# Four-layer transformer forward pass with attention, expert and ternary feed-forward phases

A Trainium2 kernel in raw Bass, and a series of changes to it. Each change is traced through the code, then its result is given.

The kernel takes four blocks of 512 tokens through nine phases, each ending in a residual sum (`post_sum`), a norm (`post_norm`) and, except in the last, a transpose (`xt`). Each attention layer is cut into 16 units, one per block and group of four heads, and `sequence` runs the tensor, scalar and vector engines through the same unit order. In one unit the tensor engine scores the unit two ahead, sums values into `bank[4 + g % 2]`, and transposes row maxima (`shift_t`) and outputs (`o_t`) through `bank[7]`; the scalar engine copies banks out, and the vector engine reduces maxima and normalises outputs into `AO`. `ao_t` transposes `AO` once per block for the output projection. Semaphores that only count upward order the engines, most waits naming a count built from a unit or block number.

## The inputs

The reference program's inputs, by name, type and shape:

~~~text
L0_attn_x: float32 [4, 512, 128]
L0_attn_time_decay: float32 [128, 1]
L0_attn_time_first: float32 [128, 1]
L0_attn_time_mix: float32 [1, 1, 128]
L0_attn_Wk: float32 [128, 128]
L0_attn_Wv: float32 [128, 128]
L0_attn_Wr: float32 [128, 128]
L0_attn_Wo: float32 [128, 128]
L0_ffn_W: float32 [8, 128, 128]
L0_ffn_b: float32 [8, 128]
L0_ffn_logits: float32 [8]
L0_ffn_u: float32 [8]
L1_attn_Wq: float32 [8, 8]
L1_attn_Wk: float32 [8, 8]
L1_attn_Wv: float32 [8, 8]
L1_attn_W_out: float32 [128, 128]
L1_attn_b_out: float32 [128]
L1_ffn_gate_w: float32 [8, 128]
L1_ffn_gate_b: float32 [8]
L1_ffn_w1: float32 [8, 128, 176]
L1_ffn_b1: float32 [8, 176]
L1_ffn_w3: float32 [8, 128, 176]
L1_ffn_b3: float32 [8, 176]
L1_ffn_w2: float32 [8, 176, 128]
L1_ffn_b2: float32 [8, 128]
L1_ffn_sw1: float32 [128, 176]
L1_ffn_sb1: float32 [176]
L1_ffn_sw3: float32 [128, 176]
L1_ffn_sb3: float32 [176]
L1_ffn_sw2: float32 [176, 128]
L1_ffn_sb2: float32 [128]
L2_attn_wq: float32 [128, 128]
L2_attn_wk: float32 [128, 128]
L2_attn_wv: float32 [128, 128]
L2_attn_wo: float32 [128, 128]
L2_ffn_ln1_w: float32 [128]
L2_ffn_ln2_w: float32 [128]
L2_ffn_wqkv: float32 [192, 128]
L2_ffn_wo: float32 [128, 128]
L2_ffn_gate_w: float32 [8, 128]
L2_ffn_w13: float32 [8, 512, 128]
L2_ffn_w2: float32 [8, 128, 256]
L3_attn_Wq: float32 [128, 128]
L3_attn_bq: float32 [128]
L3_attn_Wk: float32 [128, 32]
L3_attn_bk: float32 [32]
L3_attn_Wv: float32 [128, 32]
L3_attn_bv: float32 [32]
L3_attn_Wo: float32 [128, 128]
L3_attn_bo: float32 [128]
L3_attn_slopes: float32 [16]
L3_ffn_ln1_g: float32 [128]
L3_ffn_ln1_b: float32 [128]
L3_ffn_w1: float32 [512, 128]
L3_ffn_b1: float32 [512]
L3_ffn_ln2_g: float32 [512]
L3_ffn_ln2_b: float32 [512]
L3_ffn_w2: float32 [128, 512]
L3_ffn_b2: float32 [128]
~~~

## The kernel

This version passes the check below. Parts that the changes do not touch are left out, as marked.

~~~python
from contextlib import ExitStack
import numpy as np
import concourse.bass as bass
from concourse import mybir
F32 = mybir.dt.float32
BF16 = mybir.dt.bfloat16
ALU = mybir.AluOpType
ACT = mybir.ActivationFunctionType
AX_X = mybir.AxisListType.X
AX_XY = mybir.AxisListType.XY
P = 128
NB = 4
T = 512
NT = T // P
H = 16
HD = P // H
GH = 4
NG = H // GH
PARTS = 3
STACK = HD * PARTS * PARTS
ALIBI = 2 * PARTS
ROWS_SHIFT = P - PARTS
VW = 32
E = 8
NGATE = 9
MASKED = -1.0e30
LN_EPS = 1e-5
(L0_MIX, L0_LINEAR, L1_ATTN, L1_MOE, L2_ATTN, L2_GQA, L2_MOE, L3_ATTN, L3_FFN) = range(9)
LAST = L3_FFN
NORMS = {L0_MIX: ("ln",), L0_LINEAR: ("ln",), L1_ATTN: ("ln",), L1_MOE: ("ln",), L2_ATTN: ("ln", "rms"),
         L2_GQA: ("rms",), L2_MOE: ("ln",), L3_ATTN: ("ln", "ln"), L3_FFN: ("ln",)}
NORM_BASE = [sum(NB * len(NORMS[q]) for q in range(p)) for p in range(9)]
LAYERS = [
# ... lines 34 to 38 left out
PREP_USES = [5 if c["rope"] is not None else 3 for c in LAYERS]
PREP_BASE = [sum(NB * n for n in PREP_USES[:i]) for i in range(4)]
UNITS = NB * NG
MOE_CHUNKS = {L1_MOE: 13, L2_MOE: 16}
MOE_BASE = {L1_MOE: 0, L2_MOE: NB * 13}
# ... lines 44 to 50 left out
W_TOTAL = _at
# ... lines 52 to 56 left out
C_TOTAL = _at
# ... lines 58 to 62 left out
R_TOTAL = _at
def post_index(p, b):
    return b * 2 + p if p <= L0_LINEAR else b + NB * p
def norm_index(p, b):
    return b * 2 + p if p <= L0_LINEAR else b * len(NORMS[p]) + NORM_BASE[p]
def for_blocks(eng, body):
    body(0)
    with eng.Fori(1, NB) as b:
        body(b)
def at_least(eng, sem, count):
    if isinstance(count, int) and count <= 0:
        return
    eng.wait_ge(sem, count)
def build(nc, d):
    ctx = ExitStack()
    with ctx:
        def sb(name, shape, dt=F32):
            return ctx.enter_context(nc.sbuf_tensor(name, shape, dt))
        def sem(name):
            return ctx.enter_context(nc.semaphore(name))
        bank = [ctx.enter_context(nc.psum_tensor(f"bank{i}", [P, T], F32)) for i in range(8)]
        X = sb("X", [P, NB * T])
        X1buf = sb("X1", [P, NB * (T + 1)])
        X1 = X1buf[:, 0:NB * T]
        XTP = X1buf[:, :].rearrange("p (b t) -> p b t", b=NB)
        XT = sb("XT", [P, NB * T])
        XTS = sb("XTS", [P, T])
        WC = sb("WC", [P, W_TOTAL])
        CC = sb("CC", [P, C_TOTAL])
        RC = sb("RC", [P, R_TOTAL])
# ... lines 93 to 96 left out
        WSEL = sb("WSEL", [P, P])
        BSEL = sb("BSEL", [P, P])
# ... lines 99 to 103 left out
        SEL = sb("SEL", [P, 16, P], BF16)
        RWT = sb("RWT", [P, NB * T], BF16)
        RW9 = sb("RW9", [NGATE, NB * T])
        RWB = sb("RWB", [NGATE, T])
        FW1 = sb("FW1", [P, T])
        FW2 = sb("FW2", [P, 4, P])
        QS = sb("QS", [P, H, T], BF16)
        KS = sb("KS", [P, H, T], BF16)
        PQ = sb("PQ", [P, PARTS, T], BF16)
        PK = sb("PK", [P, PARTS, T], BF16)
        QF = sb("QF", [P, T])
        KF = sb("KF", [P, T])
        RA = sb("RA", [P, 2, T])
        SA = sb("RB", [P, 2, T + 1])
        RB = SA[:, :, 0:T]
        W0 = RA[:, :, :].rearrange("p a (n d) -> p (a n) d", d=P)
        VST = sb("VST", [P, NT, P])
        VA = sb("VA", [P, NT, H, VW])
        PT = [sb(f"PT{i}", [P, GH, T]) for i in range(2)]
        M = [sb(f"M{i}", [P, NT * GH]) for i in range(2)]
        MR = sb("MR", [P, NT * GH])
        MS = [sb(f"MS{i}", [P, NT, PARTS, GH], BF16) for i in range(2)]
        MSB = [sb(f"MSB{i}", [PARTS * GH, T], BF16) for i in range(2)]
        OT = sb("OT", [P, T])
        OR = sb("OR", [P, NT * GH])
        AO = sb("AO", [P, NT, P])
        AOT = sb("AOT", [P, T])
# ... lines 131 to 134 left out
        YB = sb("YB", [P, NT, P])
        N1 = sb("N1", [P, NT, P])
        N2 = sb("N2", [P, NT, P])
        ST = sb("ST", [P, NT, 6])
        MV = sb("MV", [P, NT, 2])
        MS2 = sb("MS2", [P, NT])
        VE = sb("VE", [P, NT])
        RSTD = sb("RSTD", [P, NT])
# ... lines 143 to 145 left out
        GL = sb("GL", [P, NB * NT, E])
        GE = sb("GE", [P, NB * NT, E])
        GB = sb("GB", [P, NB * NT, E])
        GR = sb("GR", [P, NB * NT, E])
        GO = sb("GO", [P, NB * NT, E])
        GM = sb("GM", [P, NB * NT])
        GW = sb("GW", [P, NB * NT, NGATE])
        GWR = sb("GWR", [P, NB * NT, NGATE])
        GWP = sb("GWP", [P, NB * NT, PARTS, NGATE], BF16)
# ... lines 155 to 161 left out
        SG, KV, RWKV = (PT[1][:, i, :] for i in range(3))
        cols0 = sb("cols0", [P, 4])
        HG = PT[0]
        HT2 = PT[1]
        FST = sb("FST", [P, NT, 6])
# ... lines 167 to 192 left out
        scr_q = nc.dram_tensor("scr_q", [H * STACK * T], BF16, kind="Internal").ap().tensor
        scr_k = nc.dram_tensor("scr_k", [H * STACK * T], BF16, kind="Internal").ap().tensor
        def wc(name):
            return WC[:, W_COLS[name][0]:W_COLS[name][1]]
        def cc(name, i=0, rows=P):
            return CC[0:rows, C_COLS[name][0] + i:C_COLS[name][0] + i + 1]
        def rc(name):
            return RC[:, R_COLS[name][0]:R_COLS[name][1]]
        def blk(t, b):
            return t[:, b * T:(b + 1) * T] if isinstance(b, int) else t[:, bass.ds(b * T, T)]
        def tiles(ap, n=NT):
            return ap.rearrange("p (a b) -> p a b", a=n)
        Y = bank[6]
        block = ctx.enter_context(nc.Block())
        NEXT_BIAS = {L0_MIX: lambda: BSEL[:, :], L0_LINEAR: lambda: rc("b_out"), L2_MOE: lambda: rc("bo"),
                     L3_ATTN: lambda: rc("f_b2")}
        def attn_weights(L):
            return [(WQKV1[:, 0, :], None, WQKV1[:, 1, :], None, WQKV1[:, 2, :], wc("l1_out")),
                    (wc("l2_q"), wc("l2_qs"), wc("l2_k"), wc("l2_ks"), wc("l2_v"), wc("l2_o")),
                    (wc("g_q"), wc("g_qs"), wc("g_k"), wc("g_ks"), wc("g_v"), wc("g_o")),
                    (wc("l3_q"), None, wc("l3_k"), None, wc("l3_v"), wc("l3_o"))][L]
        def prep_uses(L):
            return ["q", "qs", "k", "ks", "v"] if LAYERS[L]["rope"] is not None else ["q", "k", "v"]
        def prep_places(L):
            if LAYERS[L]["rope"] is not None:
                return {(0, 0): 0, (0, 2): 1, (1, 0): 2, (1, 2): 3, (2, 0): 4}
            return {(0, 0): 0, (0, 2): 1, (2, 0): 2}
        def U(L, b, g):
            return (b + NB * L) * NG + g
        def half(L, b, g):
            return (b + NB * L) * 2 + g // 2
        def sequence(L, unit, Fori):
            unit(0, 0, ahead=(0, 2))
            with Fori(0, NB - 1) as b:
                unit(b, 1, ahead=(b, 3), prep=b + 1)
                unit(b, 2, ahead=(b + 1, 0))
                unit(b, 3, ahead=(b + 1, 1))
                unit(b + 1, 0, ahead=(b + 1, 2), end=b)
            unit(NB - 1, 1, ahead=(NB - 1, 3))
            unit(NB - 1, 2)
            unit(NB - 1, 3)
        def q_from(L, t):
            return t * P if LAYERS[L]["causal"] else 0
        def k_to(L, t):
            return (t + 1) * P if LAYERS[L]["causal"] else T
        def kv_slot(L, g, j):
            return g if LAYERS[L]["kv"] == NG else g * GH + j
        @block.sync
        def _(sp):
# ... lines 242 to 265 left out
            def store_parts(L, b):
                B = b + NB * L
# ... lines 268 to 279 left out
            def load_stack(L, b, g):
                u = U(L, b, g)
                at_least(sp, st_ready, (u - 3) * 16)
                sp.dma_start(QS[0:STACK, g * GH:(g + 1) * GH, :],
                             bass.AP(tensor=scr_q, offset=g * GH * STACK * T, ap=[[T, STACK], [STACK * T, GH], [1, T]])
                             ).then_inc(stack_landed[g], 16)
                n = GH if LAYERS[L]["kv"] == H else 1
                sp.dma_start(KS[0:STACK, g * n:(g + 1) * n, :],
                             bass.AP(tensor=scr_k, offset=g * n * STACK * T, ap=[[T, STACK], [STACK * T, n], [1, T]])
                             ).then_inc(stack_landed[g], 16)
            def load_shift(L, b, g):
                at_least(sp, m_evac, U(L, b, g) + 1)
                for i in range(PARTS):
                    sp.dma_start(QS[ROWS_SHIFT + i:ROWS_SHIFT + i + 1, g * GH:(g + 1) * GH, :],
                                 MSB[g % 2][i * GH:(i + 1) * GH, :]).then_inc(shift_landed[g % 2], 16)
            def attention_sp(L):
                if LAYERS[L]["alibi"]:
                    sp.wait_ge(slope_ready, 1)
                    at_least(sp, st_ready, 16 * U(L, 0, 0))
                    for i in range(PARTS):
                        for k in range(2):
                            r = STACK + 2 * i + k
                            sp.dma_start(QS[r:r + 1, :, :], slope_w[:, i, :]).then_inc(alibi_rows, 16)
                    sp.dma_start(KS[STACK:STACK + ALIBI, 0:NG, :], d["kpos"]).then_inc(alibi_rows, 16)
                store_parts(L, 0)
                for g in range(NG):
# ... lines 306 to 329 left out
            with sp.Fori(0, NB) as b:
                sp.wait_ge(normed, b + 4 * LAST + 1)
                sp.dma_start(d["out"][bass.ds(b, 1)].rearrange("a (t p) c -> p (a t) c", p=P), N1[:, :, :]).then_inc(out_done, 16)
            sp.wait_ge(out_done, 16 * NB)
        @block.gpsimd
        def _(pool):
            g = nc.gpsimd
            def wait(sem, count):
                at_least(pool, sem, count)
                if not isinstance(count, int):
                    pool.sem_inc(pool_passed, 1)
# ... lines 341 to 356 left out
            def rstd(idx, eps):
                wait(var_ready, idx + 1)
                g.tensor_scalar(VE[:, :], MS2[:, :], eps, 1.0, ALU.add, ALU.mult)
                pool.drain()
                g.tensor_tensor(RSTD[:, :], VE[:, :], neg_half[:, :], ALU.pow).then_inc(rstd_ready, 1)
            def post(p, b):
                pi = post_index(p, b)
                n0 = norm_index(p, b)
                if p == L2_GQA:
                    wait(var_ready, n0 + 1)
                    g.tensor_copy(blk(X1, b), YB[:, :, :].rearrange("p a b -> p (a b)")).then_inc(x_saved, 1)
                    rstd(n0, LN_EPS)
                    return
                rstd(n0, LN_EPS)
                if p == LAST:
                    return
                wait(normed, pi + 1) if len(NORMS[p]) == 1 else wait(var_ready, n0 + 2)
                if p in NEXT_BIAS:
                    if p == L0_MIX:
                        wait(sel_ready, 1)
                    bias = NEXT_BIAS[p]()
                    g.tensor_tensor(tiles(blk(X, b)), N1[:, :, :], bias.rearrange("p (a b) -> p a b", a=1).to_broadcast([P, NT, P]),
                                    ALU.add).then_inc(x_saved, 1)
                else:
                    g.tensor_copy(blk(X, b), N1[:, :, :].rearrange("p a b -> p (a b)")).then_inc(x_saved, 1)
                if len(NORMS[p]) == 2:
                    rstd(n0 + 1, LN_EPS)
            wait(ld_x, 48)
            wait(c0b, 1)
            def layer0_pool(b):
                wait(kvr_ready, b)
                xs = XTP[:, b, 0:T] if isinstance(b, int) else XTP[:, bass.ds(b, 1), 0:T].rearrange("p a b -> p (a b)")
                g.tensor_tensor(XM0, xs, cols0[:, 0:1].to_broadcast([P, T]), ALU.mult).then_inc(xm0_ready, 1)
                post(L0_MIX, b)
                post(L0_LINEAR, b)
            for_blocks(pool, layer0_pool)
            def split(src, tmp, parts, n):
                g.tensor_copy(parts[0:n, 0, :], src)
                pool.drain()
                g.tensor_tensor(tmp, src, parts[0:n, 0, :], ALU.subtract)
                pool.drain()
                g.tensor_copy(parts[0:n, 1, :], tmp)
                pool.drain()
                g.tensor_tensor(parts[0:n, 2, :], tmp, parts[0:n, 1, :], ALU.subtract).then_inc(parts_ready, 1)
            def prep_pool(L, b):
                B = b + NB * L
# ... lines 403 to 420 left out
            def place_v(L, b, gg):
                c = LAYERS[L]
                n = GH if c["kv"] == H else 1
                wait(prep_evac, (b + 1) * PREP_USES[L] + PREP_BASE[L])
                wait(pv_done, (U(L, b, gg) - 3) * NT)
                g.tensor_copy(VA[:, :, gg * n:(gg + 1) * n, 0:HD],
                              VST[:, :, gg * n * HD:(gg + 1) * n * HD].rearrange("p t (h e) -> p t h e", e=HD)
                              ).then_inc(v_placed, 1)
# ... lines 429 to 448 left out
                    def body(b):
                        wait(gt_evac, b * 2 + 2)
                        wait(y_ready, b + NB * p)
                        g.tensor_copy(RWB[:, :], blk(RW9, b)).then_inc(rwb_ready, 1)
                        post(p, b)
# ... lines 454 to 463 left out
            def ffn_pool(b):
                wait(xt_evac, b + NB * LAST - NB + 1)
                wait(fu_ready, b * NT)
                g.tensor_copy(XTS[:, :], blk(XT, b)).then_inc(xts_ready, 1)
                wait(fv_ready, b + 1)
                g.tensor_scalar(VE[:, :], MS2[:, :], LN_EPS, 1.0, ALU.add, ALU.mult)
                pool.drain()
                g.tensor_tensor(RSTD[:, :], VE[:, :], neg_half[:, :], ALU.pow).then_inc(fr_ready, 1)
                post(LAST, b)
            for_blocks(pool, ffn_pool)
        @block.scalar
        def _(act):
            a = nc.scalar
            def xt_out(p, b):
                act.wait_ge(xt_ready, post_index(p, b) + 1)
                dst = XTS[:, :] if p == L0_MIX else blk(XT, b)
                src = (bank[6] if p in (L1_ATTN, L2_ATTN, L2_GQA, L3_ATTN) else bank[7])[:, :]
# ... lines 481 to 501 left out
            def layer0_act(b):
                act.wait_ge(km_ready, b + 1)
                a.activation(KE, KM, ACT.Exp).then_inc(ke_ready, 1)
                a.activation(SG, bank[2][:, :], ACT.Sigmoid).then_inc(sg_ready, 1)
                xt_out(L0_MIX, b)
                xt_out(L0_LINEAR, b)
            for_blocks(act, layer0_act)
            def prep_act(L, b, i):
                c = LAYERS[L]
                B = b + NB * L
# ... lines 512 to 514 left out
                if what == "v":
                    act.wait_ge(proj_ready, base + i + 1)
                    at_least(act, v_placed, B * NG)
                    if c["alibi"]:
                        return
# ... lines 520 to 523 left out
                    at_least(act, parts_ready, B * 2 - (1 if what == "q" else 0))
                    if c["alibi"] and what == "q":
                        r = a.activation(f[0:n, :], bank[6][0:n, :], ACT.Identity, scale=HD ** -0.5, bias=bqs[:, :])
                    elif c["alibi"]:
                        r = a.activation(f[0:n, :], bank[6][0:n, :], ACT.Identity, bias=cc("bk", rows=n))
                    else:
                        r = a.activation(f[0:n, :], bank[6][0:n, :], ACT.Copy)
                    r.then_inc(prep_evac, 1)
            def m_out(L, b, g):
                w = U(L, b, g)
                act.wait_ge(mt_ready, w + 1)
                at_least(act, shift_landed[g % 2], half(L, b, g) * 48)
                a.activation(MSB[g % 2][:, :], bank[7][0:PARTS * GH, 0:T // 2].bitcast(BF16), ACT.Copy).then_inc(m_evac, 1)
            def o_out(L, u, g):
                act.wait_ge(pv_done, (u + 1) * NT)
                a.activation(OT[:, :], bank[4 + g % 2][:, :], ACT.Copy).then_inc(o_evac, 1)
            def ao_out(L, b):
                B = b + NB * L
                act.wait_ge(ao_ready, B + 1)
                at_least(act, y_ready, b + NB * LAYERS[L]["phase"])
                a.activation(AOT[:, :], bank[6][:, :], ACT.Copy).then_inc(ao_evac, 1)
            def attention_act(L):
                c = LAYERS[L]
                p = c["phase"]
                for i in range(PREP_USES[L]):
                    prep_act(L, 0, i)
                m_out(L, 0, 0)
                places = prep_places(L)
                def unit(b, g, ahead=None, prep=None, end=None):
                    u = U(L, b, g)
                    for kt in range(NT):
                        q0 = q_from(L, kt)
                        at_least(act, pv_done, u * NT + kt - 1)
                        for j in range(GH):
# ... lines 558 to 561 left out
                            if prep is not None and j % 2 and (kt, j - 1) in places:
                                prep_act(L, prep, places[(kt, j - 1)])
                            if kt == 0 and j == 3 and not (isinstance(b, int) and b == 0 and g == 0):
                                o_out(L, u - 1, g - 1)
                            if kt == 1 and j == 0 and not (g == 3 and ahead is None):
                                m_out(L, b + (g + 1) // NG, (g + 1) % NG)
                            if end is not None and kt == 2 and j == 1:
                                ao_out(L, end)
                            if end is not None and kt == 3 and j == 3:
                                xt_out(p, end)
                sequence(L, unit, act.Fori)
                o_out(L, U(L, NB - 1, NG - 1), NG - 1)
                ao_out(L, NB - 1)
                xt_out(p, NB - 1)
# ... lines 576 to 608 left out
            def ffn_act(b):
                for i in range(NT):
                    act.wait_ge(fb_ready, b * NT + i + 1)
                    a.activation(HG[:, i, :], HG[:, i, :], ACT.Gelu).then_inc(fg_ready, 1)
                for c in range(4):
                    act.wait_ge(ft_ready, b * 4 + c + 1)
                    if c == 0:
                        at_least(act, y_ready, b + NB * LAST)
                    a.activation(HT2[:, c, :], bank[2 + c % 2][:, :], ACT.Identity, scale=cc("f_ln2_g", c), bias=cc("f_ln2_b", c)).then_inc(ft_evac, 1)
            for_blocks(act, ffn_act)
        @block.vector
        def _(dve):
            v = nc.vector
            def stats(src):
                for i in range(NT):
                    v.bn_stats(ST[:, i, :], src[:, i, :])
                dve.drain()
                for i in range(NT):
                    v.bn_aggr(MV[:, i, :], ST[:, i, :])
                dve.drain()
            def norm(kind, src, dst, idx, first):
                stats(src)
                if kind == "ln":
                    v.tensor_copy(MS2[:, :], MV[:, :, 1]).then_inc(var_ready, 1)
                else:
                    v.tensor_tensor(MS2[:, :], MV[:, :, 0], MV[:, :, 0], ALU.mult)
                    dve.drain()
                    v.tensor_tensor(MS2[:, :], MS2[:, :], MV[:, :, 1], ALU.add).then_inc(var_ready, 1)
            def scale(kind, src, dst, idx):
                dve.wait_ge(rstd_ready, idx + 1)
                for i in range(NT):
                    if kind == "ln":
                        r = v.tensor_scalar(dst[:, i, :], src[:, i, :], MV[:, i, 0:1], RSTD[:, i:i + 1], ALU.subtract, ALU.mult)
                    else:
                        r = v.tensor_scalar(dst[:, i, :], src[:, i, :], RSTD[:, i:i + 1], None, ALU.mult)
                return r
            def post_sum(p, b):
                pi = post_index(p, b)
                dve.wait_ge(y_ready, pi + 1)
                before = NB * LAST if p == LAST else pi
                at_least(dve, x_saved, before)
                at_least(dve, xt_ready, before)
                if p == LAST:
                    at_least(dve, out_done, b * 16)
                if p == L2_MOE:
                    v.tensor_tensor(YB[:, :, :], tiles(Y[:, :]), tiles(blk(X1, b)), ALU.add).then_inc(y_added, 1)
                    dve.drain()
                    v.tensor_tensor(YB[:, :, :], YB[:, :, :], tiles(blk(X, b)), ALU.add)
                else:
                    v.tensor_tensor(YB[:, :, :], tiles(Y[:, :]), tiles(blk(X, b)), ALU.add).then_inc(y_added, 1)
                dve.drain()
                norm(NORMS[p][0], YB, N1, 0, True)
            def post_norm(p, b):
                n0 = norm_index(p, b)
                if len(NORMS[p]) == 1:
                    scale(NORMS[p][0], YB, N2 if p == L2_GQA else N1, n0).then_inc(normed, 1)
                    return
                scale(NORMS[p][0], YB, N1, n0)
                dve.drain()
                norm(NORMS[p][1], N1, N2, 1, False)
                scale(NORMS[p][1], N1, N2, n0 + 1).then_inc(normed, 1)
            dve.wait_ge(ld_0, 48)
# ... lines 671 to 683 left out
            v.tensor_reduce(sel0[:, 4, 4:5], sel0[:, 7, :], AX_X, ALU.max)
            dve.drain()
            v.tensor_scalar(sel0[:, 8, :], sel0[:, 7, :], sel0[:, 4, 4:5], None, ALU.is_equal)
            dve.drain()
            for i in range(E):
                b0 = rc("l0_b")[:, i * P:(i + 1) * P]
                if i == 0:
                    v.tensor_scalar(WSEL[:, :], W0[:, 0, :], sel0[:, 8, 0:1], None, ALU.mult)
                    r = v.tensor_scalar(BSEL[:, :], b0, sel0[:, 8, 0:1], None, ALU.mult)
                else:
                    v.scalar_tensor_tensor(WSEL[:, :], W0[:, i, :], sel0[:, 8, i:i + 1], WSEL[:, :], ALU.mult, ALU.add)
                    r = v.scalar_tensor_tensor(BSEL[:, :], b0, sel0[:, 8, i:i + 1], BSEL[:, :], ALU.mult, ALU.add)
                dve.drain()
            v.tensor_scalar(cols0[:, 0:1], cc("mix"), -1.0, 1.0, ALU.mult, ALU.add).then_inc(c0b, 1)
            v.tensor_scalar(zcol[:, :], cc("mix"), 0.0, None, ALU.mult).then_inc(sel_ready, 1)
            dve.drain().then_inc(o_normed, 1)
            dve.wait_ge(c0a, 1)
            dve.wait_ge(ld_x, 48)
            def layer0_dve(b):
                xb = XTP[:, b, 1:T + 1] if isinstance(b, int) else XTP[:, bass.ds(b, 1), 1:T + 1].rearrange("p a b -> p (a b)")
                dve.wait_ge(xm0_ready, b + 1)
                v.scalar_tensor_tensor(XM, xb, cc("mix"), XM0, ALU.mult, ALU.add).then_inc(xm_ready, 1)
                dve.wait_ge(kvr_ready, b + 1)
                v.tensor_scalar(KM, bank[0][:, :], 60.0, None, ALU.min).then_inc(km_ready, 1)
                dve.wait_ge(ke_ready, b + 1)
                v.tensor_tensor(KV, KE, bank[1][:, :], ALU.mult)
                dve.drain()
                for i, src in enumerate((KV, KE)):
                    v.tensor_tensor_scan(SA[:, i, 1:T + 1], cols0[:, 2:3].to_broadcast([P, T]), src, 0.0, ALU.mult, ALU.add)
                dve.drain()
                v.scalar_tensor_tensor(KV, KV, cols0[:, 3:4], SA[:, 0, 0:T], ALU.mult, ALU.add)
                v.scalar_tensor_tensor(KE, KE, cols0[:, 3:4], SA[:, 1, 0:T], ALU.mult, ALU.add)
                dve.drain()
                v.tensor_scalar(KE, KE, 1e-9, None, ALU.add)
                dve.drain()
                v.reciprocal(KE, KE)
                dve.drain()
                v.tensor_tensor(KV, KV, KE, ALU.mult)
                dve.drain()
                dve.wait_ge(sg_ready, b + 1)
                v.tensor_tensor(RWKV, KV, SG, ALU.mult).then_inc(rwkv_ready, 1)
                post_sum(L0_MIX, b)
                post_norm(L0_MIX, b)
                post_sum(L0_LINEAR, b)
                post_norm(L0_LINEAR, b)
            for_blocks(dve, layer0_dve)
            def prep_dve(L, b, i):
                c = LAYERS[L]
                B = b + NB * L
# ... lines 733 to 735 left out
                if what == "v":
                    if c["alibi"]:
                        dve.wait_ge(proj_ready, base + i + 1)
                        at_least(dve, v_placed, B * NG)
                        v.tensor_tensor(VST[:, :, 0:nk], tiles(bank[6][:, :])[:, :, 0:nk],
                                        rc("bv").rearrange("p (a b) -> p a b", a=1).to_broadcast([P, NT, nk]), ALU.add).then_inc(prep_evac, 1)
                elif c["rope"] is not None:
# ... lines 743 to 745 left out
                    at_least(dve, parts_ready, B * 2 - 1 + k)
                    v.tensor_tensor((RB if sw else RA)[0:n, k, :], bank[6][0:n, :], tables[0:n, c["rope"], int(sw), :],
                                    ALU.mult).then_inc(prep_evac, 1)
            def reduce(L, b, g, i):
                w = U(L, b, g)
                kl = k_to(L, i // GH)
                dve.wait_ge(s_ready, w * 16 + i + 1)
                v.tensor_reduce(M[g % 2][:, i:i + 1], bank[i % 2][:, 0:kl], AX_X, ALU.max, negate=True).then_inc(max_done, 1)
            def shift(L, b, g):
                w = U(L, b, g)
                m = M[g % 2][:, :].rearrange("p (t j) -> p t j", j=GH)
                r = MR[:, :].rearrange("p (t j) -> p t j", j=GH)
                s = MS[g % 2]
                dve.drain()
                at_least(dve, mt_ready, w - 1)
                v.tensor_copy(s[:, :, 0, :], m)
                dve.drain()
                v.tensor_tensor(r, m, s[:, :, 0, :], ALU.subtract)
                dve.drain()
                v.tensor_copy(s[:, :, 1, :], r)
                dve.drain()
                v.tensor_tensor(s[:, :, 2, :], r, s[:, :, 1, :], ALU.subtract).then_inc(m_split, 1)
            def o_norm(L, b, g, u):
                dve.wait_ge(ot_ready, u + 1)
                o = bank[7][:, :].rearrange("p (t j e) -> p t j e", t=NT, j=GH)
                r = OR[:, :].rearrange("p (t j e) -> p t j e", t=NT, j=GH)
                v.reciprocal(r, o[:, :, :, HD:HD + 1])
                dve.drain()
                v.tensor_tensor(AO[:, :, g * 32:(g + 1) * 32].rearrange("p t (j e) -> p t j e", j=GH), o[:, :, :, 0:HD],
                                r.to_broadcast([P, NT, GH, HD]), ALU.mult).then_inc(o_normed, 1)
            def attention_dve(L):
                p = LAYERS[L]["phase"]
                for i in range(PREP_USES[L]):
                    prep_dve(L, 0, i)
                for g in range(2):
                    for i in range(16):
                        reduce(L, 0, g, i)
                    shift(L, 0, g)
                places = prep_places(L)
                def unit(b, g, ahead=None, prep=None, end=None):
                    u = U(L, b, g)
                    for kt in range(NT):
                        for j in range(GH):
                            if ahead is not None:
                                reduce(L, *ahead, kt * GH + j)
                            if prep is not None and j % 2 and (kt, j - 1) in places:
                                prep_dve(L, prep, places[(kt, j - 1)])
                            if kt == 1 and j == 2 and not (isinstance(b, int) and b == 0 and g == 0):
                                if g:
                                    o_norm(L, b, g - 1, u - 1)
                                else:
                                    o_norm(L, b - 1, NG - 1, u - 1)
                            if end is not None and kt == 2 and j == 3:
                                post_sum(p, end)
# ... lines 800 to 803 left out
                sequence(L, unit, dve.Fori)
                o_norm(L, NB - 1, NG - 1, U(L, NB - 1, NG - 1))
                post_sum(p, NB - 1)
                post_norm(p, NB - 1)
# ... lines 808 to 819 left out
            def gates(p):
# ... lines 821 to 838 left out
                dve.drain()
                top(GB[:, :, :], GO[:, :, :], GR[:, :, :], True)
                v.scalar_tensor_tensor(GB[:, :, :], GO[:, :, :], MASKED, GB[:, :, :], ALU.mult, ALU.add)
                dve.drain()
                top(GB[:, :, :], GL[:, :, :], GR[:, :, :], False)
                v.tensor_tensor(GO[:, :, :], GO[:, :, :], GL[:, :, :], ALU.add)
                dve.drain()
# ... lines 846 to 887 left out
            def ternary():
                dve.wait_ge(ld_f, 48)
                w2 = FW2[:, :, :].rearrange("p a b -> p (a b)")
                v.tensor_reduce(qa[:, 0, 0:1], FW1[:, :], AX_X, ALU.add, apply_absolute_value=True)
                v.tensor_reduce(qa[:, 0, 1:2], w2, AX_X, ALU.add, apply_absolute_value=True).then_inc(qs_ready, 1)
                dve.wait_ge(qm_ready, 1)
                v.tensor_scalar(qa[:, 0, 2:4], bank[5][:, 0:2], 1.0 / (T * P), 1e-5, ALU.mult, ALU.max)
# ... lines 895 to 949 left out
        def _(pe):
            mm = nc.tensor.matmul
            tr = nc.tensor.transpose
            def xt(p, b, to):
                src = N2 if p in (L2_ATTN, L2_GQA, L3_ATTN) else N1
                pe.wait_ge(normed, post_index(p, b) + 1)
                at_least(pe, xt_evac, post_index(p, b))
                for i in range(NT):
                    r = tr(to[:, i * P:(i + 1) * P], src[:, i, :], ident[:, :])
                r.then_inc(xt_ready, 1)
            def y_out(lhs, w, b, p):
                for i in range(NT):
                    r = mm(Y[:, i * P:(i + 1) * P], lhs[:, i * P:(i + 1) * P], w, start=True, stop=True)
                r.then_inc(y_ready, 1)
            pe.wait_ge(ld_w, 16)
            pe.wait_ge(ld_x, 48)
            def layer0_pe(b):
                pe.wait_ge(xm_ready, b + 1)
                at_least(pe, xt_evac, b * 2)
                for i, n in enumerate(("l0_k", "l0_v", "l0_r")):
                    r = mm(bank[i][:, :], wc(n), XM, start=True, stop=True)
                r.then_inc(kvr_ready, 1)
                pe.wait_ge(rwkv_ready, b + 1)
# ... lines 973 to 979 left out
            def prep_pe(L, b, i):
                c = LAYERS[L]
                B = b + NB * L
# ... lines 983 to 985 left out
                if i == 0:
                    at_least(pe, xt_evac, post_index(c["phase"] - 1, b) + 1)
                    if not isinstance(b, int):
                        pe.wait_ge(xt_evac, b + NB * c["phase"] - 1)
                w = attn_weights(L)[("q", "qs", "k", "ks", "v").index(what)]
                n = w.shape[1]
                if what == "v":
                    pe.wait_ge(xts_ready, B + 1)
                    for t in range(NT):
                        r = mm(bank[6][:, t * P:t * P + n], XTS[:, t * P:(t + 1) * P], w, start=True, stop=True)
                else:
                    if not isinstance(b, int) and n < P:
                        pe.sem_inc(pe_passed, 1)
                    r = mm(bank[6][0:n, :], w, blk(XT, b), start=True, stop=True)
                r.then_inc(proj_ready, 1)
            def score(L, b, g, i):
# ... lines 1002 to 1010 left out
                r = mm(s[:, 0:kl], QS[0:ROWS_SHIFT, g * GH + j, t * P:(t + 1) * P], KS[0:ROWS_SHIFT, kv_slot(L, g, j), 0:kl],
                       start=True, stop=not LAYERS[L]["causal"])
                if LAYERS[L]["causal"]:
                    r = mm(s[:, kl - P:kl], identb[:, :], maskb[:, :], start=False, stop=True)
                r.then_inc(s_ready, 1)
            def score_t(L, b, g, kt, j):
                u = U(L, b, g)
                n = u * 16 + kt * GH + j
                q0 = q_from(L, kt)
                if kt == 0 and j == 0:
                    pe.wait_ge(shift_landed[g % 2], (half(L, b, g) + 1) * 48)
                at_least(pe, exp_done, n - 1)
                s = bank[2 + j % 2]
                r = mm(s[:, 0:T - q0], KS[:, kv_slot(L, g, j), kt * P:(kt + 1) * P], QS[:, g * GH + j, q0:T],
                       start=True, stop=not LAYERS[L]["causal"])
                if LAYERS[L]["causal"]:
                    r = mm(s[:, 0:P], maskb[:, :], identb[:, :], start=False, stop=True)
                r.then_inc(st_ready, 1)
            def values(L, b, g, kt):
                u = U(L, b, g)
                q0 = q_from(L, kt)
                if kt == 0:
                    pe.wait_ge(v_placed, u + 1)
                pe.wait_ge(exp_done, u * 16 + kt * GH + GH)
                for j in range(GH):
                    r = mm(bank[4 + g % 2][32 * j:32 * (j + 1), q0:T], VA[:, kt, kv_slot(L, g, j), :], PT[kt % 2][:, j, q0:T],
                           start=(kt == 0), stop=(kt == NT - 1))
                r.then_inc(pv_done, 1)
            def shift_t(L, b, g):
                w = U(L, b, g)
                pe.wait_ge(m_split, w + 1)
                pe.wait_ge(o_normed, w - 1) if not isinstance(w, int) or w > 1 else None
                to = bank[7][0:PARTS * GH, 0:T // 2].bitcast(BF16)
                for t in range(NT):
                    r = tr(to[:, t * P:(t + 1) * P], MS[g % 2][:, t, :, :].rearrange("p a b -> p (a b)"), identb[:, :])
                r.then_inc(mt_ready, 1)
            def o_t(L, u, shifts, last=False):
                pe.wait_ge(o_evac, u + 1)
                pe.wait_ge(m_evac, shifts)
                if last:
                    pe.wait_ge(o_normed, u + 1)
                for t in range(NT):
                    r = tr(bank[7][:, t * P:(t + 1) * P], OT[:, t * P:(t + 1) * P], ident[:, :])
                r.then_inc(ot_ready, 1)
            def ao_t(L, b, preps):
                pe.wait_ge(o_normed, U(L, b, NG - 1) + 2)
                at_least(pe, prep_evac, preps)
                for t in range(NT):
                    r = tr(bank[6][:, t * P:(t + 1) * P], AO[:, t, :], ident[:, :])
                r.then_inc(ao_ready, 1)
            def attention_pe(L):
                c = LAYERS[L]
                p = c["phase"]
                wo = attn_weights(L)[5]
                at_least(pe, xt_evac, NB * p)
                if L == 0:
                    pe.wait_ge(ld_1, 16 * (2 + 3 * H + 4))
                    pe.wait_ge(pool_const, 4)
                for i in range(PREP_USES[L]):
                    prep_pe(L, 0, i)
                for g in range(2):
# ... lines 1072 to 1075 left out
                def unit(b, g, ahead=None, prep=None, end=None):
                    u = U(L, b, g)
                    first = isinstance(b, int) and b == 0 and g == 0
                    last = g == 3 and ahead is None
                    for kt in range(NT):
                        for j in range(GH):
                            score_t(L, b, g, kt, j)
                            if ahead is not None:
                                score(L, *ahead, kt * GH + j)
                            if prep is not None and (kt, j) in places:
                                prep_pe(L, prep, places[(kt, j)])
                            if j == 1 and kt:
                                values(L, b, g, kt - 1)
                            if j == 1 and kt == 0 and not first:
                                values(L, b - 1 if g == 0 else b, (g - 1) % NG, NT - 1)
                            if kt == 0 and j == 3 and not last:
                                shift_t(L, b + (g + 1) // NG, (g + 1) % NG)
                            if kt == 1 and j == 1 and not first:
                                o_t(L, u - 1, u + 1 if last else u + 2, last)
                            if end is not None and (kt, j) == (2, 0):
                                ao_t(L, end, (end + 2) * PREP_USES[L] + PREP_BASE[L])
                            if end is not None and (kt, j) == (2, 3):
                                pe.wait_ge(ao_evac, end + NB * L + 1)
                                y_out(AOT, wo, end, p)
                            if end is not None and (kt, j) == (3, 3):
                                xt(p, end, bank[6])
                sequence(L, unit, pe.Fori)
                values(L, NB - 1, NG - 1, NT - 1)
                o_t(L, U(L, NB - 1, NG - 1), U(L, NB - 1, NG - 1) + 1, True)
                ao_t(L, NB - 1, NB * PREP_USES[L] + PREP_BASE[L])
                pe.wait_ge(ao_evac, NB * L + NB)
                y_out(AOT, wo, NB - 1, p)
                xt(p, NB - 1, bank[6])
            def moe_pe(p):
                gi = 0 if p == L1_MOE else 1
                n = MOE_CHUNKS[p]
                pe.wait_ge(xt_evac, NB * p)
                pe.wait_ge(ld_m1 if p == L1_MOE else ld_m2, 80 if p == L1_MOE else 64)
                pe.wait_ge(pool_const, 5)
                for i in range(NB * NT):
                    r = mm(bank[5][:, i * E:(i + 1) * E], XT[:, i * P:(i + 1) * P], wc("l1_gate" if p == L1_MOE else "l2_gate"),
                           start=True, stop=True)
                r.then_inc(lg_ready, 1)
                pe.wait_ge(gw_ready, gi + 1)
# ... lines 1120 to 1129 left out
                def up(b, c):
                    k0 = b * n + MOE_BASE[p]
                    at_least(pe, u_ready, k0 + c - 1)
                    at_least(pe, h_ready, k0 + c - 1)
                    mm(bank[c % 2][:, :], MW1[:, c * P:(c + 1) * P], blk(XT, b), start=True, stop=True)
                    mm(bank[2 + c % 2][:, :], MW3[:, c * P:(c + 1) * P], blk(XT, b), start=True, stop=True)
                    mm(bank[4 + c % 2][:, :], SEL[:, c, :], blk(RWT, b), start=True, stop=True).then_inc(ab_ready, 1)
                def down(b, c):
                    k0 = b * n + MOE_BASE[p]
                    if c == 0:
                        at_least(pe, y_added, b + NB * p)
                    pe.wait_ge(h_ready, k0 + c + 1)
                    for i in range(NT):
                        r = mm(Y[:, i * P:(i + 1) * P], H1[c % 2][:, i * P:(i + 1) * P], MW2[:, c, :], start=(c == 0 and i == 0),
                               stop=(p == L2_MOE and c == n - 1), skip_group_check=True)
                    r.then_inc(yc_done, 1)
                def body(b):
# ... lines 1147 to 1151 left out
                    if p == L1_MOE:
                        pe.wait_ge(rwb_ready, b + 1)
                        for i in range(NT):
                            r = mm(Y[:, i * P:(i + 1) * P], RWB[:, i * P:(i + 1) * P], MB2[:, :], start=False, stop=True, skip_group_check=True)
                    else:
                        r = None
# ... lines 1158 to 1163 left out
                if p == L1_MOE:
                    pe.wait_ge(qs_ready, 1)
                    mm(bank[5][:, 0:2], ones[:, :], qa[:, 0, 0:2], start=True, stop=True).then_inc(qm_ready, 1)
            attention_pe(0)
            moe_pe(L1_MOE)
# ... lines 1169 to 1172 left out
            def ffn_pe(b):
                pe.wait_ge(xts_ready, b + NB * 4 + 1)
                for i in range(NT):
                    at_least(pe, fb_ready, b * NT + i - 1)
                    if i == 0:
                        pe.wait_ge(xt_evac, NB * LAST)
                    mm(bank[i % 2][:, :], XTS[:, i * P:(i + 1) * P], FW1[:, :], start=True, stop=True).then_inc(fu_ready, 1)
                pe.wait_ge(fn_ready, b + 1)
                for c in range(4):
# ... lines 1182 to 1184 left out
                    r.then_inc(ft_ready, 1)
                at_least(pe, y_added, b + NB * LAST)
                for c in range(4):
                    pe.wait_ge(ft_evac, b * 4 + c + 1)
# ... lines 1189 to 1193 left out
def _rotary(interleaved):
    freqs = np.float32(1.0) / np.float32(10000.0) ** (np.arange(0, HD, 2, dtype=np.float32) / np.float32(HD))
    angle = np.arange(T, dtype=np.float32)[None, :] * freqs[:, None].astype(np.float32)
    ch = np.arange(P) % HD
    f = ch // 2 if interleaved else ch % (HD // 2)
    sign = np.where((ch % 2 == 0) if interleaved else (ch < HD // 2), -1.0, 1.0).astype(np.float32)
    return np.stack([np.cos(angle)[f], np.sin(angle)[f] * sign[:, None]]).astype(np.float32)
def _swap(n, interleaved):
    ch = np.arange(n)
    return ch ^ 1 if interleaved else ch ^ (HD // 2)
def kernel(**inputs):
# ... lines 1205 to 1224 left out
    def col(v):
        out = np.zeros((-(-v.size // P) * P,), np.float32)
        out[:v.size] = v.reshape(-1)
        return out.reshape(-1, P).T
# ... lines 1229 to 1247 left out
    def up(we, ws):
        out = np.zeros((P, n1), np.float32)
        out[:, :E * f1] = we.transpose(1, 0, 2).reshape(P, E * f1)
        out[:, E * f1:(E + 1) * f1] = ws
        return out
# ... lines 1253 to 1274 left out
    arrays["kpos"] = c(np.broadcast_to(np.tile(kp, (PARTS, 1))[:, None, :], (ALIBI, NG, T)))
    nc = bacc.Bacc("TRN2", target_bir_lowering=False, num_devices=1)
    d = {n: nc.dram_tensor("in_" + n, v.shape, mybir.dt.from_np(v.dtype), kind="ExternalInput").ap() for n, v in arrays.items()}
    d["out"] = nc.dram_tensor("out_x", (NB, T, P), F32, kind="ExternalOutput").ap()
# ... lines 1279 to 1282 left out
~~~

## The check

Each version is built for the chip and then run in the instruction-level simulator with its race detector on. The run must end, and the outputs must be finite and agree with the reference within bounds. A version can fail by a data race (a PSUM bank conflict among them), a semaphore race, a deadlock, NaN or inf, wrong values, a read of memory that it has not written, or a refusal by the build. The simulator fills memory that was never written with NaN and refuses most reads of bytes that still belong to an earlier tile.

## Change 1, to the kernel above

~~~diff
--- before.py
+++ after.py
@@ -536,6 +536,7 @@
                 a.activation(MSB[g % 2][:, :], bank[7][0:PARTS * GH, 0:T // 2].bitcast(BF16), ACT.Copy).then_inc(m_evac, 1)
             def o_out(L, u, g):
                 act.wait_ge(pv_done, (u + 1) * NT)
+                at_least(act, ot_ready, u)
                 a.activation(OT[:, :], bank[4 + g % 2][:, :], ACT.Copy).then_inc(o_evac, 1)
             def ao_out(L, b):
                 B = b + NB * L
@@ -645,9 +646,8 @@
             def post_sum(p, b):
                 pi = post_index(p, b)
                 dve.wait_ge(y_ready, pi + 1)
-                before = NB * LAST if p == LAST else pi
-                at_least(dve, x_saved, before)
-                at_least(dve, xt_ready, before)
+                at_least(dve, x_saved, pi)
+                at_least(dve, xt_ready, pi)
                 if p == LAST:
                     at_least(dve, out_done, b * 16)
                 if p == L2_MOE:
@@ -696,7 +696,6 @@
                 dve.drain()
             v.tensor_scalar(cols0[:, 0:1], cc("mix"), -1.0, 1.0, ALU.mult, ALU.add).then_inc(c0b, 1)
             v.tensor_scalar(zcol[:, :], cc("mix"), 0.0, None, ALU.mult).then_inc(sel_ready, 1)
-            dve.drain().then_inc(o_normed, 1)
             dve.wait_ge(c0a, 1)
             dve.wait_ge(ld_x, 48)
             def layer0_dve(b):
@@ -767,6 +766,8 @@
                 v.tensor_tensor(s[:, :, 2, :], r, s[:, :, 1, :], ALU.subtract).then_inc(m_split, 1)
             def o_norm(L, b, g, u):
                 dve.wait_ge(ot_ready, u + 1)
+                if g == 0:
+                    at_least(dve, ao_ready, b + NB * L)
                 o = bank[7][:, :].rearrange("p (t j e) -> p t j e", t=NT, j=GH)
                 r = OR[:, :].rearrange("p (t j e) -> p t j e", t=NT, j=GH)
                 v.reciprocal(r, o[:, :, :, HD:HD + 1])
@@ -1030,6 +1031,7 @@
                 u = U(L, b, g)
                 q0 = q_from(L, kt)
                 if kt == 0:
+                    at_least(pe, o_evac, u - 1)
                     pe.wait_ge(v_placed, u + 1)
                 pe.wait_ge(exp_done, u * 16 + kt * GH + GH)
                 for j in range(GH):
@@ -1039,21 +1041,20 @@
             def shift_t(L, b, g):
                 w = U(L, b, g)
                 pe.wait_ge(m_split, w + 1)
-                pe.wait_ge(o_normed, w - 1) if not isinstance(w, int) or w > 1 else None
+                at_least(pe, o_normed, w - 2)
                 to = bank[7][0:PARTS * GH, 0:T // 2].bitcast(BF16)
                 for t in range(NT):
                     r = tr(to[:, t * P:(t + 1) * P], MS[g % 2][:, t, :, :].rearrange("p a b -> p (a b)"), identb[:, :])
                 r.then_inc(mt_ready, 1)
-            def o_t(L, u, shifts, last=False):
+            def o_t(L, u, shifts):
                 pe.wait_ge(o_evac, u + 1)
                 pe.wait_ge(m_evac, shifts)
-                if last:
-                    pe.wait_ge(o_normed, u + 1)
+                at_least(pe, o_normed, u)
                 for t in range(NT):
                     r = tr(bank[7][:, t * P:(t + 1) * P], OT[:, t * P:(t + 1) * P], ident[:, :])
                 r.then_inc(ot_ready, 1)
             def ao_t(L, b, preps):
-                pe.wait_ge(o_normed, U(L, b, NG - 1) + 2)
+                pe.wait_ge(o_normed, U(L, b, NG - 1) + 1)
                 at_least(pe, prep_evac, preps)
                 for t in range(NT):
                     r = tr(bank[6][:, t * P:(t + 1) * P], AO[:, t, :], ident[:, :])
@@ -1091,7 +1092,7 @@
                             if kt == 0 and j == 3 and not last:
                                 shift_t(L, b + (g + 1) // NG, (g + 1) % NG)
                             if kt == 1 and j == 1 and not first:
-                                o_t(L, u - 1, u + 1 if last else u + 2, last)
+                                o_t(L, u - 1, u + 1 if last else u + 2)
                             if end is not None and (kt, j) == (2, 0):
                                 ao_t(L, end, (end + 2) * PREP_USES[L] + PREP_BASE[L])
                             if end is not None and (kt, j) == (2, 3):
@@ -1101,7 +1102,7 @@
                                 xt(p, end, bank[6])
                 sequence(L, unit, pe.Fori)
                 values(L, NB - 1, NG - 1, NT - 1)
-                o_t(L, U(L, NB - 1, NG - 1), U(L, NB - 1, NG - 1) + 1, True)
+                o_t(L, U(L, NB - 1, NG - 1), U(L, NB - 1, NG - 1) + 1)
                 ao_t(L, NB - 1, NB * PREP_USES[L] + PREP_BASE[L])
                 pe.wait_ge(ao_evac, NB * L + NB)
                 y_out(AOT, wo, NB - 1, p)
~~~

The change drops the extra `o_normed` increment and restates its waits, adds waits on `ot_ready`, `ao_ready` and `o_evac`, and makes `post_sum` wait for `pi` in every phase. Two things are to be checked: whether every restated `o_normed` wait still covers the `o_norm` call it guards, and whether `x_saved` and `xt_ready` reach `pi` for every block of phase `LAST`.

Each `o_norm` adds one to `o_normed`, so without the setup increment the count is u + 1 once unit u is normalised. On the tensor engine, from a layer's third unit on, the last `o_t` before `shift_t` of unit w is that of w - 3, whose `o_norm` gives w - 2; a layer's first two `shift_t` calls follow the earlier layer's last `ao_t`, which waited for its final `o_norm`. `o_t` of unit u needs the `o_norm` of u - 1, count u. `ao_t` needs unit `U(L, b, NG - 1)`, one more than its number. So every guarded `o_norm` call is still covered.

In the lines printed, only `post` adds to `x_saved`, once per call, and for `p == LAST` it returns right after `rstd(n0, LN_EPS)`. Eight earlier phases of four blocks give 32. In phase `LAST`, `pi` is b + 32, so block 0 passes with 32 and block 1 asks for 33.

The vector engine parks at `at_least(dve, x_saved, pi)`, one line ahead of the same demand on `xt_ready`. Its `norm` for block 1 never adds to `var_ready`, gpsimd parks in `rstd`, and the output loop waits for `normed` at 34. No instruction still to come adds to `x_saved`: a deadlock.

Verdict: it deadlocks.

Result: the version deadlocked.

~~~text
DeadlockException: Deadlock detected!
simulate(): machine quiescent with 6 timeline(s) still parked — deadlock:
  The program has branches, so an instruction said to be still to come may never run.
  Core 0: DVE is stuck at I-7743 (EventSemaphore, just before kernel.py:658): pool_x_saved (Sem115) is 32 and must be >= 33. Everything found on this core that adds to it has run; PL I-1443 (TensorTensor, kernel.py:378) is the last in program order.
  Core 0: ACT is stuck at I-4283 (Activation, kernel.py:613): dve_up (Sem175) is 8 and must be >= 9. DVE I-7702 (TensorTensor, kernel.py:934) adds 1 on each pass of its loop, and DVE is stuck in that loop at I-7743; 3 more instructions would add to it.
[cut]
~~~

## Change 2, to the kernel above

~~~diff
--- before.py
+++ after.py
@@ -536,6 +536,7 @@
                 a.activation(MSB[g % 2][:, :], bank[7][0:PARTS * GH, 0:T // 2].bitcast(BF16), ACT.Copy).then_inc(m_evac, 1)
             def o_out(L, u, g):
                 act.wait_ge(pv_done, (u + 1) * NT)
+                at_least(act, ot_ready, u)
                 a.activation(OT[:, :], bank[4 + g % 2][:, :], ACT.Copy).then_inc(o_evac, 1)
             def ao_out(L, b):
                 B = b + NB * L
@@ -696,7 +697,6 @@
                 dve.drain()
             v.tensor_scalar(cols0[:, 0:1], cc("mix"), -1.0, 1.0, ALU.mult, ALU.add).then_inc(c0b, 1)
             v.tensor_scalar(zcol[:, :], cc("mix"), 0.0, None, ALU.mult).then_inc(sel_ready, 1)
-            dve.drain().then_inc(o_normed, 1)
             dve.wait_ge(c0a, 1)
             dve.wait_ge(ld_x, 48)
             def layer0_dve(b):
@@ -1030,6 +1030,7 @@
                 u = U(L, b, g)
                 q0 = q_from(L, kt)
                 if kt == 0:
+                    at_least(pe, o_evac, u - 1)
                     pe.wait_ge(v_placed, u + 1)
                 pe.wait_ge(exp_done, u * 16 + kt * GH + GH)
                 for j in range(GH):
@@ -1039,21 +1040,20 @@
             def shift_t(L, b, g):
                 w = U(L, b, g)
                 pe.wait_ge(m_split, w + 1)
-                pe.wait_ge(o_normed, w - 1) if not isinstance(w, int) or w > 1 else None
+                at_least(pe, o_normed, w - 2)
                 to = bank[7][0:PARTS * GH, 0:T // 2].bitcast(BF16)
                 for t in range(NT):
                     r = tr(to[:, t * P:(t + 1) * P], MS[g % 2][:, t, :, :].rearrange("p a b -> p (a b)"), identb[:, :])
                 r.then_inc(mt_ready, 1)
-            def o_t(L, u, shifts, last=False):
+            def o_t(L, u, shifts):
                 pe.wait_ge(o_evac, u + 1)
                 pe.wait_ge(m_evac, shifts)
-                if last:
-                    pe.wait_ge(o_normed, u + 1)
+                at_least(pe, o_normed, u)
                 for t in range(NT):
                     r = tr(bank[7][:, t * P:(t + 1) * P], OT[:, t * P:(t + 1) * P], ident[:, :])
                 r.then_inc(ot_ready, 1)
             def ao_t(L, b, preps):
-                pe.wait_ge(o_normed, U(L, b, NG - 1) + 2)
+                pe.wait_ge(o_normed, U(L, b, NG - 1) + 1)
                 at_least(pe, prep_evac, preps)
                 for t in range(NT):
                     r = tr(bank[6][:, t * P:(t + 1) * P], AO[:, t, :], ident[:, :])
@@ -1091,7 +1091,7 @@
                             if kt == 0 and j == 3 and not last:
                                 shift_t(L, b + (g + 1) // NG, (g + 1) % NG)
                             if kt == 1 and j == 1 and not first:
-                                o_t(L, u - 1, u + 1 if last else u + 2, last)
+                                o_t(L, u - 1, u + 1 if last else u + 2)
                             if end is not None and (kt, j) == (2, 0):
                                 ao_t(L, end, (end + 2) * PREP_USES[L] + PREP_BASE[L])
                             if end is not None and (kt, j) == (2, 3):
@@ -1101,7 +1101,7 @@
                                 xt(p, end, bank[6])
                 sequence(L, unit, pe.Fori)
                 values(L, NB - 1, NG - 1, NT - 1)
-                o_t(L, U(L, NB - 1, NG - 1), U(L, NB - 1, NG - 1) + 1, True)
+                o_t(L, U(L, NB - 1, NG - 1), U(L, NB - 1, NG - 1) + 1)
                 ao_t(L, NB - 1, NB * PREP_USES[L] + PREP_BASE[L])
                 pe.wait_ge(ao_evac, NB * L + NB)
                 y_out(AOT, wo, NB - 1, p)
~~~

The change removes the setup increment of `o_normed`, lowers the counts waited for in `shift_t` and `ao_t`, makes `o_t` always wait, and adds waits on `ot_ready` and `o_evac`. Two things are to be checked: whether each new `o_normed` count covers the last reader of `bank[7]` or writer of `AO`, and whether the added waits can all be met, loop counts at `b` = 0 included.

Every `o_norm` adds one, so `o_normed` is u + 1 after unit u. From a layer's third unit on, the tensor engine issues `shift_t` of w in unit w - 1 at `kt` 0, and the last `o_t` before it is that of w - 3, read by the `o_norm` that gives w - 2. A layer's first two `shift_t` calls follow the earlier layer's last `ao_t`, which waited for its final `o_norm`. `o_t` of u follows the read that gives u. `ao_t` waits for the count of group 3, the last writer of `AO`. The next block's group 0 writes `AO` only after an `o_t` issued behind `ao_t`.

`o_out` of u asks for the `o_t` of u - 1, issued in unit u (for a layer's first unit, in the tail before it), ahead of the `values` whose `pv_done` it already needs. `values` of u asks for `o_out` of u - 2, whose own waits name only `values` and `o_t` calls issued before unit u. `o_t` of u asks for the `o_norm` of u - 1, which needs the `o_t` one unit earlier.

The loop starts at `unit(b, 1, ...)`, so with `b` = 0 in the first layer the smallest register counts are exactly 0, which any semaphore meets. Integer counts of 0 or less return in `at_least`.

Verdict: it passes the check.

Result: the version passed the check.

## Change 3, on top of change 2

~~~diff
--- before.py
+++ after.py
@@ -697,6 +697,7 @@
                 dve.drain()
             v.tensor_scalar(cols0[:, 0:1], cc("mix"), -1.0, 1.0, ALU.mult, ALU.add).then_inc(c0b, 1)
             v.tensor_scalar(zcol[:, :], cc("mix"), 0.0, None, ALU.mult).then_inc(sel_ready, 1)
+            dve.drain().then_inc(o_normed, 1)
             dve.wait_ge(c0a, 1)
             dve.wait_ge(ld_x, 48)
             def layer0_dve(b):
@@ -767,6 +768,8 @@
                 v.tensor_tensor(s[:, :, 2, :], r, s[:, :, 1, :], ALU.subtract).then_inc(m_split, 1)
             def o_norm(L, b, g, u):
                 dve.wait_ge(ot_ready, u + 1)
+                if g == 0:
+                    at_least(dve, ao_ready, b + NB * L)
                 o = bank[7][:, :].rearrange("p (t j e) -> p t j e", t=NT, j=GH)
                 r = OR[:, :].rearrange("p (t j e) -> p t j e", t=NT, j=GH)
                 v.reciprocal(r, o[:, :, :, HD:HD + 1])
~~~

The change adds a setup increment of `o_normed` after a drain, and makes `o_norm` wait on `ao_ready` when `g` is 0. Two things are to be checked: whether the `o_normed` counts in `ao_t` and `o_t` still imply that the needed `o_norm` has finished with `AO` and `bank[7]`, and whether `ao_ready` reaches its count without waiting on that same `o_norm`.

`dve.drain().then_inc(o_normed, 1)` puts the count at 1 before any unit, so it stands at u + 2 after the `o_norm` of unit u. `ao_t` waits for `U(L, b, NG - 1) + 1`, a value that group 2 already supplies. Group 3 writes columns 96 to 127 of `AO`. In unit (b + 1, 0) the tensor engine issues group 3's `o_t` at `kt` 1 and `ao_t` at `kt` 2; group 3's `o_norm` waits only for that `o_t`, through `ot_ready`. Neither wait orders the transposes of `AO` against this write, so block 0 of the first attention layer already has a data race on `AO`.

`o_t` is short by one too: count u now implies unit u - 2, while unit u - 1 read `bank[7]` last. Unit (NB - 1, 3) has no `shift_t` in front to cover this, but it runs after block 0's `ao_t`, so `AO` is met first.

The `ao_ready` wait closes no circle. Group 0 of block b is normalised in unit (b, 1), and the earlier block's `ao_t`, in unit (b, 0), needs only earlier units.

Verdict: it fails with a data race.

Result: the version failed with a data race.

~~~text
RaceCondition: Single-core race (core 0)
WRITE(AO) without proper synchronization with prior op READ(AO) which is PE instruction #375, but this WRITE is only synchronized with PE instructions through #370.
Prior Instruction I-8651 :  PE Matmult wait:S[prep_evac]>=R[PE_tmp_8648] out=[dt.float32@bank6_set:[[512, 128], [1, 128]]] in=[dt.float32@ident_set:[[128, 128], [1, 128]], dt.float32@AO_set:[[512, 128], [1, 128]]] start_tensor_calc=True stop_tensor_calc=True is_transpose=True tile_size=(128, 128) tile_position=(0, 0) 
Current Instruction I-4926 : DVE TensorTensor out=[dt.float32@AO_set+96:[[512, 128], [128, 4], [1, 32]]] in=[dt.float32@bank7_set:[[512, 128], [32, 16], [1, 8]], dt.float32@OR_set:[[16, 128], [1, 16], [0, 8]]] op=AluOpType.mult  update:S[dve_o]++1
~~~

## Change 4, to the kernel above

~~~diff
--- before.py
+++ after.py
@@ -1039,7 +1039,7 @@
             def shift_t(L, b, g):
                 w = U(L, b, g)
                 pe.wait_ge(m_split, w + 1)
-                pe.wait_ge(o_normed, w - 1) if not isinstance(w, int) or w > 1 else None
+                at_least(pe, o_normed, w - 2)
                 to = bank[7][0:PARTS * GH, 0:T // 2].bitcast(BF16)
                 for t in range(NT):
                     r = tr(to[:, t * P:(t + 1) * P], MS[g % 2][:, t, :, :].rearrange("p a b -> p (a b)"), identb[:, :])
~~~

The change lowers the `o_normed` count that `shift_t` waits for by one and issues the wait through `at_least`. Two things are to be checked: whether `o_norm` has finished reading `bank[7]` before `shift_t` and the `o_t` behind it write there, and whether the wait is well formed where a loop register makes `w - 2` zero.

The setup increment stands, so `o_normed` is u + 2 after unit u, and count w - 2 implies only the `o_norm` of w - 4. From a layer's fourth unit on, `bank[7]` was last filled before `shift_t` of w by the `o_t` of w - 3. The line above, `pe.wait_ge(m_split, w + 1)`, needs `shift` of w, which opens with `dve.drain()` and splits all 16 columns of `M[g % 2]`. Column 15 is reduced in unit w - 2 at `kt` 3, `j` 3, behind that unit's `o_norm` of w - 3 at `kt` 1, `j` 2. So that read of `bank[7]` has ended before `shift_t` writes. The `o_t` behind it, of w - 2, follows the same read. In unit (NB - 1, 3) and the tail, where no `shift_t` stands in front, `o_t` keeps its own `o_normed` wait under `last`. A layer's first three `shift_t` calls follow the previous layer's last `ao_t`, which waited for that layer's final `o_norm`.

Integer w of 0 and 1 gives -2 and -1, and `at_least` returns. The smallest register w is 2, in `unit(b, 1, ...)` with `b` = 0; it waits for 0, which always holds.

Verdict: it passes the check.

Result: the version passed the check.

## Change 5, on top of change 2

~~~diff
--- before.py
+++ after.py
@@ -767,6 +767,8 @@
                 v.tensor_tensor(s[:, :, 2, :], r, s[:, :, 1, :], ALU.subtract).then_inc(m_split, 1)
             def o_norm(L, b, g, u):
                 dve.wait_ge(ot_ready, u + 1)
+                if g == 0:
+                    at_least(dve, ao_ready, b + NB * L)
                 o = bank[7][:, :].rearrange("p (t j e) -> p t j e", t=NT, j=GH)
                 r = OR[:, :].rearrange("p (t j e) -> p t j e", t=NT, j=GH)
                 v.reciprocal(r, o[:, :, :, HD:HD + 1])
~~~

The change makes `o_norm` wait, for the first head group of a block, until `ao_ready` counts the transposes of all earlier blocks. Two things are to be checked: whether `ao_t` for the earlier block can always run before that `o_norm` without depending on it, and whether `b + NB * L` equals the number of `ao_ready` increments due by then in every layer.

The tensor engine issues `ao_t` for block b - 1 in unit (b, 0) at `kt` 2, `j` 0. It waits for the `o_norm` of (b - 1, 3), which the vector engine issues in unit (b, 0) at `kt` 1, `j` 2, and for `prep_evac` counts of blocks up to b, whose projections belong to unit (b - 1, 1) or earlier. The `o_norm` of (b, 0) comes a unit later, in (b, 1), and has `g` 0; the one that `ao_t` needs has `g` 3 and skips the new wait. The line above the new one already asks for the `o_t` of (b, 0), issued behind `ao_t`. The Trainium skill's page "TensorE: Matmul & The Clock Gate" states that matmuls, transposes among them, complete in program order, so `ao_ready` has its count by then.

Each `ao_t` adds one to `ao_ready`. A layer calls it for `end` 0, 1 and 2 in the loop and once in the tail, which makes `NB`. Before (b, 0), L whole layers and b blocks give exactly `b + NB * L`. In the first layer with `b` = 0 the register count is 0 and holds at once.

Verdict: it passes the check.

Result: the version passed the check.

## Change 6, on top of change 5

~~~diff
--- before.py
+++ after.py
@@ -1042,7 +1042,7 @@
             def shift_t(L, b, g):
                 w = U(L, b, g)
                 pe.wait_ge(m_split, w + 1)
-                at_least(pe, o_normed, w - 2)
+                pe.wait_ge(o_normed, w - 1) if not isinstance(w, int) or w > 1 else None
                 to = bank[7][0:PARTS * GH, 0:T // 2].bitcast(BF16)
                 for t in range(NT):
                     r = tr(to[:, t * P:(t + 1) * P], MS[g % 2][:, t, :, :].rearrange("p a b -> p (a b)"), identb[:, :])
~~~

The change makes `shift_t` wait for `o_normed` to reach `w - 1` in place of `w - 2`, skipping the wait for integer `w` up to 1. Two things are to be checked: whether the integer guard leaves out only waits that have nothing to protect, and whether the `o_norm` supplying that count can finish before the tensor engine passes `shift_t`.

Integer w of 0 or 1 would ask for -1 or 0, and no `o_t` has filled `bank[7]` before those two calls, so the guard drops nothing needed. At w = 2 the call sits in the `Fori` loop with a register count, and the wait is issued.

With no setup increment, `o_normed` is u + 1 after unit u, so count w - 1 means the `o_norm` of w - 2. The tensor engine issues `shift_t` of w in unit w - 1 at `kt` 0, `j` 3, and the `o_t` of w - 2 in that same unit at `kt` 1, `j` 1. That `o_norm` opens with `dve.wait_ge(ot_ready, u + 1)`, which only this `o_t` satisfies.

For w = 2 in unit (0, 1), the tensor engine holds at `shift_t` until `o_normed` is 1. Before it, the unit's scores for group 3 stop at index 3, so `s_ready` is 52. The vector engine's `reduce` of index 4 needs 53, and the `o_norm` of unit 0 stands behind it at `kt` 1, `j` 2. The score, the `o_t` and hence the increment all lie behind `shift_t`: the circle is closed and the kernel deadlocks.

Verdict: it deadlocks.

Result: the version deadlocked.

~~~text
DeadlockException: Deadlock detected!
simulate(): machine quiescent with 15 timeline(s) still parked — deadlock:
  Core 0: PE waits for DVE, DVE waits for PE.
  The program has branches, so an instruction said to be still to come may never run.
  Core 0: PE is stuck at I-8101 (Matmult, kernel.py:1048): dve_o (Sem147) is 0 and must be >= 1. DVE I-4676 (TensorTensor, kernel.py:776) would add 1, but comes 9 instructions after I-4661, where DVE is stuck; 31 more instructions would add to it.
  Core 0: DVE is stuck at I-4661 (TensorReduce, kernel.py:753): pe_scores (Sem137) is 52 and must be >= 53. PE I-8047 (Matmult, kernel.py:1013) adds 1 on each pass of its loop, and PE is stuck in that loop at I-8101; 463 more instructions would add to it.
  Core 0: ACT is stuck at I-1644 (Activation, kernel.py:561): pe_scores_t (Sem1
~~~

## Change 7, on top of change 5

~~~diff
--- before.py
+++ after.py
@@ -1032,7 +1032,6 @@
                 u = U(L, b, g)
                 q0 = q_from(L, kt)
                 if kt == 0:
-                    at_least(pe, o_evac, u - 1)
                     pe.wait_ge(v_placed, u + 1)
                 pe.wait_ge(exp_done, u * 16 + kt * GH + GH)
                 for j in range(GH):
~~~

The change removes the wait on `o_evac` that `values` makes before its first key tile. Two things are to be checked: whether `o_out` has finished reading `bank[4 + g % 2]` for unit `u - 2` before `values` restarts accumulation there, and whether that order also holds for the first units of a layer, after the previous layer's tail.

`values` for unit u restarts `bank[4 + g % 2]` with `start=(kt == 0)`. That bank last held unit u - 2, and `o_out` of u - 2 brings `o_evac` to u - 1 when its copy into `OT` is done. The tensor engine issues `o_t` of u - 2 in unit u - 1 at `kt` 1, `j` 1, behind `pe.wait_ge(o_evac, u + 1)`, which for that unit asks for exactly u - 1. The first `values` of unit u is issued one whole unit later, at `kt` 1, `j` 1 of unit u. Matmuls on this engine start in program order, so it cannot start before the copy has ended.

Let s be a layer's first unit. The previous layer's tail issues `o_t` of s - 1 and there waits for `o_evac` at s, so both banks are copied out. Units s and s + 1 need s - 1 and s, and both hold. From s + 2 on, the `o_t` of s was issued in unit s + 1 and the first argument applies. In the first layer s is 0: the dropped counts were -1 and 0, with no earlier unit in either bank.

Verdict: it passes the check.

Result: the version passed the check.

## Change 8, on top of change 5

~~~diff
--- before.py
+++ after.py
@@ -536,7 +536,6 @@
                 a.activation(MSB[g % 2][:, :], bank[7][0:PARTS * GH, 0:T // 2].bitcast(BF16), ACT.Copy).then_inc(m_evac, 1)
             def o_out(L, u, g):
                 act.wait_ge(pv_done, (u + 1) * NT)
-                at_least(act, ot_ready, u)
                 a.activation(OT[:, :], bank[4 + g % 2][:, :], ACT.Copy).then_inc(o_evac, 1)
             def ao_out(L, b):
                 B = b + NB * L
~~~

The change removes the wait on `ot_ready` that `o_out` makes before copying a bank into `OT`. Two things are to be checked: whether the `pv_done` count implies that the transposes of `o_t` for the preceding unit have finished reading `OT`, and whether the same holds for the `o_out` calls after `sequence` and at the start of the next layer.

`o_out` of unit u overwrites `OT`, which the four transposes of `o_t` for u - 1 read. It still waits for `pv_done` at (u + 1) * 4. `values` adds one per key tile, on the last of its matmuls, so that count needs the `values` of unit u with `kt` 3. The tensor engine issues this in unit u + 1 at `kt` 0, `j` 1; the `o_t` of u - 1 went out in unit u at `kt` 1, `j` 1, well ahead. The Trainium skill's page "TensorE: Matmul & The Clock Gate" describes a transpose as a matmul in transpose mode and states that matmuls finish in program order. The count therefore implies that `OT` has been read.

After `sequence`, `o_out` of the last unit waits for the tail's `values(L, NB - 1, NG - 1, NT - 1)`, which follows the `o_t` of group 2 issued in unit (NB - 1, 3). In the next layer, with first unit s, the first `o_out` waits for the fourth `values` of s, issued in unit (0, 1), behind the earlier tail's `o_t` of s - 1. Both places keep the order.

Verdict: it passes the check.

Result: the version passed the check.
